# A change to a kernel

A Trainium2 kernel in raw Bass. Each change is traced through the code before it is run; then its result is given, and at the end why.

## The inputs

From the reference program:

~~~python
kernel_name = 'mk_macaron_d1_jaxref_r8_874586'
_drawn_inputs = setup_inputs
def setup_inputs(seed: int=0):
    np.random.seed(seed)
    _w = jnp.asarray
    def _L0_attn_setup():
        import jax, jax.numpy as jnp
        import numpy as np
        B, T, C = (64, 32, 128)
        N_HEAD, HEAD_SIZE, KV_RANK = (16, 64, 128)
        BLOCK_SIZE = 32
        key = jax.random.key(seed)
        ks = jax.random.split(key, 5)
        HD = N_HEAD * HEAD_SIZE
        def init(k, shape):
            fan_in = shape[0]
            bound = 1.0 / np.sqrt(fan_in)
            return jax.random.uniform(k, shape, jnp.float32, -bound, bound)
        return {'x': jax.random.normal(ks[0], (B, T, C), jnp.float32), 'w_kv_down': init(ks[1], (C, KV_RANK)), 'w_kv_up': init(ks[2], (KV_RANK, 2 * HD)), 'w_q': init(ks[3], (C, HD)), 'w_out': init(ks[4], (HD, C))}
    _L0_attn_in = _L0_attn_setup()
    def _L0_ffn_setup():
        import jax, jax.numpy as jnp
        import numpy as np
        D_MODEL = 128
        HIDDEN = 512
        NUM_EXPERTS = 8
        TOP_K = 2
        NUM_SHARED = 2
        def _gelu(x):
            return jax.nn.gelu(x, approximate=False)
        key = jax.random.key(seed)
        ks = jax.random.split(key, 12)
        s = 0.02
        return {'x': jax.random.normal(ks[0], (2, 256, D_MODEL), dtype=jnp.float32), 'rW': jax.random.normal(ks[1], (D_MODEL, NUM_EXPERTS), dtype=jnp.float32) * s, 'rb': jnp.zeros((NUM_EXPERTS,), dtype=jnp.float32), 'W1': jax.random.normal(ks[2], (NUM_EXPERTS, D_MODEL, HIDDEN), dtype=jnp.float32) * s, 'b1': jnp.zeros((NUM_EXPERTS, HIDDEN), dtype=jnp.float32), 'W2': jax.random.normal(ks[3], (NUM_EXPERTS, HIDDEN, D_MODEL), dtype=jnp.float32) * s, 'b2': jnp.zeros((NUM_EXPERTS, D_MODEL), dtype=jnp.float32), 'sW1': jax.random.normal(ks[4], (NUM_SHARED, D_MODEL, HIDDEN), dtype=jnp.float32) * s, 'sb1': jnp.zeros((NUM_SHARED, HIDDEN), dtype=jnp.float32), 'sW2': jax.random.normal(ks[5], (NUM_SHARED, HIDDEN, D_MODEL), dtype=jnp.float32) * s, 'sb2': jnp.zeros((NUM_SHARED, D_MODEL), dtype=jnp.float32)}
    _L0_ffn_in = _L0_ffn_setup()
    _d = {'L0_attn_x': _L0_attn_in['x'], 'L0_attn_w_kv_down': _L0_attn_in['w_kv_down'], 'L0_attn_w_kv_up': _L0_attn_in['w_kv_up'], 'L0_attn_w_q': _L0_attn_in['w_q'], 'L0_attn_w_out': _L0_attn_in['w_out'], 'L0_ffn_rW': _L0_ffn_in['rW'], 'L0_ffn_rb': _L0_ffn_in['rb'], 'L0_ffn_W1': _L0_ffn_in['W1'], 'L0_ffn_b1': _L0_ffn_in['b1'], 'L0_ffn_W2': _L0_ffn_in['W2'], 'L0_ffn_b2': _L0_ffn_in['b2'], 'L0_ffn_sW1': _L0_ffn_in['sW1'], 'L0_ffn_sb1': _L0_ffn_in['sb1'], 'L0_ffn_sW2': _L0_ffn_in['sW2'], 'L0_ffn_sb2': _L0_ffn_in['sb2']}
    _x0 = _d['L0_attn_x']
    _d['L0_attn_x'] = jax.random.normal(jax.random.fold_in(jax.random.key(seed), 1), (1, 2048, 128), dtype=_x0.dtype)
    del _x0
    return _d
def setup_inputs(seed=0):
    import zlib
    import numpy as np
    out = dict(_drawn_inputs(seed))
    spreads = {'L0_ffn_rb': (0.0, 0.1),
     'L0_ffn_b1': (0.0, 0.465),
     'L0_ffn_b2': (0.0, 0.1),
     'L0_ffn_sb1': (0.0, 0.472),
     'L0_ffn_sb2': (0.0, 0.1)}
    factors = {'L0_attn_w_kv_down': 3.661,
     'L0_attn_w_kv_up': 3.688,
     'L0_attn_w_q': 8.0,
     'L0_attn_w_out': 3.715}
    for name, (base, spread) in spreads.items():
        noise = np.random.default_rng([zlib.crc32(name.encode()), seed]).standard_normal(out[name].shape)
        drawn = base * np.exp(spread * noise) if base else spread * noise
        out[name] = jnp.asarray(drawn.astype(out[name].dtype))
    for name, factor in factors.items():
        out[name] = (out[name] * factor).astype(out[name].dtype)
    return out
~~~

## The kernel

This version passes the check below. Parts that the changes do not touch are left out, as marked.

~~~python
from contextlib import ExitStack
import numpy as np
import concourse.bass as bass
from concourse import mybir
F32 = mybir.dt.float32
F32R = mybir.dt.float32r
BF16 = mybir.dt.bfloat16
ALU = mybir.AluOpType
ACT = mybir.ActivationFunctionType
AX = mybir.AxisListType
P = 128
BANK = 512
# ... lines 13 to 15 left out
GQ = BANK // P
# ... lines 17 to 20 left out
def macaron_kernel(nc, x, w_kv_down, w_kv_up, w_q, w_out, rW, rb, W1, b1, W2, b2, sW1, sb1, sW2, sb2, out):
    T, C = x.shape[1], x.shape[2]
    TILES = T // P
    GROUPS = T // BANK
    HD = w_q.shape[1]
    DH = 64
    PAIRS = HD // (2 * DH)
    E, _, HID = W1.shape
    S = sW1.shape[0]
    ALL = E + S
    HT = HID // P
    SCALE = float(DH) ** -0.5
    STEPS = head_steps(TILES)
    NS = len(STEPS)
    CHUNKS = max_chunks(TILES)
# ... lines 36 to 47 stand in the diff
        def sem(name):
            return ctx.enter_context(nc.semaphore(name))
        bank = [ctx.enter_context(nc.psum_tensor(f"bank{i}", [P, BANK], F32)) for i in range(8)]
        resid = sb("resid", [P, TILES, P])
        xn = sb("xn", [P, TILES, P])
        latT = xn[:].rearrange("p a c -> p (a c)")
        xnT = sb("xnT", [P, T])
# ... lines 55 to 61 stand in the diff
        b1T = sb("b1T", [P, ALL, HT])
        b2_sb = sb("b2_sb", [E, P])
        sb2_all = sb("sb2_all", [P, S, P])
        rw_sb = sb("rw_sb", [P, E])
        rb_all = sb("rb_all", [P, E])
# ... lines 67 to 73 stand in the diff
        ident = sb("ident", [P, P])
        ident_b = sb("ident_b", [P, P], BF16)
        mask_qk = sb("mask_qk", [P, P], BF16)
# ... lines 77 to 103 stand in the diff
        w1_loaded = sem("w1_loaded")
        w2_loaded = sem("w2_loaded")
        pool_passed = sem("pool_passed")
        pool_step, consts_ready = sem("pool_step"), sem("consts_ready")
        dve_step = sem("dve_step")
        var_ready, rstd_ready, xn_ready = sem("var_ready"), sem("rstd_ready"), sem("xn_ready")
        xnT_mm, xnT_copied, xnT_split = sem("xnT_mm"), sem("xnT_copied"), sem("xnT_split")
        w1_hi_ready, w1_lo_ready = sem("w1_hi_ready"), sem("w1_lo_ready")
        gate_mm, gap_ready, gap_exp = sem("gate_mm"), sem("gap_ready"), sem("gap_exp")
        gate_ready, wT_mm, wT_copied, bias_mm = sem("gate_ready"), sem("wT_mm"), sem("wT_copied"), sem("bias_mm")
        b1_mm, b1T_ready = sem("b1_mm"), sem("b1T_ready")
        bias_read, rows_split, recip_done = (
            sem("bias_read"), sem("rows_split"), sem("recip_done"))
        h_mm, gelu_done, y_mm, y_added = sem("h_mm"), sem("gelu_done"), sem("y_mm"), sem("y_added")
        lat_mm, lat_copied = sem("lat_mm"), sem("lat_copied")
        wpair_loaded, wo_loaded = sem("wpair_loaded"), sem("wo_loaded")
        proj_mm, staged = sem("proj_mm"), sem("staged")
# ... lines 121 to 130 stand in the diff
        block = ctx.enter_context(nc.Block())
        @block.sync
        def _(sp):
            sp.dma_start(resid[:], x_tok).then_inc(x_loaded, 16)
            sp.dma_start(rw_sb[:], rW).then_inc(small_loaded, 16)
            sp.dma_start(rb_all[:], rb.rearrange("(a e) -> a e", a=1).broadcast_to([P, E])).then_inc(small_loaded, 16)
            sp.dma_start(b1_rows[0:E * HT, :], b1.rearrange("e (h p) -> (e h) p", p=P)).then_inc(small_loaded, 16)
            sp.dma_start(b1_rows[E * HT:ALL * HT, :], sb1.rearrange("e (h p) -> (e h) p", p=P)).then_inc(small_loaded, 16)
            for e in range(ALL):
                src = W1[e] if e < E else sW1[e - E]
                sp.dma_start(w1_raw(e), src).then_inc(w1_loaded, 16)
            for s in range(S):
                sp.dma_start(sb2_all[:, s, :], sb2[s:s + 1, :].broadcast_to([P, P])).then_inc(small_loaded, 16)
            sp.dma_start(b2_sb[:], b2).then_inc(small_loaded, 16)
            sp.dma_start(wdown[:], w_kv_down).then_inc(small_loaded, 16)
            for e in range(ALL):
                src = W2[e] if e < E else sW2[e - E]
# ... lines 148 to 162 stand in the diff
                sp.dma_start(q_hi_m[h][DH:DH + 1, :].bitcast(F32), max_hi[:].bitcast(F32)).then_inc(rows_loaded, 16)
                sp.dma_start(q_hi_m[h][DH + 1:DH + 2, :].bitcast(F32), max_lo[:].bitcast(F32)).then_inc(rows_loaded, 16)
# ... lines 165 to 182 stand in the diff
            sp.dma_start(out_tok, resid[:]).then_inc(out_stored, 16)
            sp.wait_ge(out_stored, 16)
        @block.gpsimd
        def _(pool):
            pool.memset(ident[:], 0.0).then_inc(pool_step, 1)
            pool.memset(mask_qk[:], 0.0).then_inc(pool_step, 1)
            pool.memset(mask_kq[:], 0.0).then_inc(pool_step, 1)
            pool.memset(minus_half[:], -0.5).then_inc(pool_step, 1)
            pool.wait_ge(pool_step, 4)
            pool.affine_select(out=ident[:], in_=ident[:], compare_op=ALU.not_equal, fill=1.0, base=0,
                               pattern=[[-1, P]], channel_multiplier=1).then_inc(pool_step, 1)
            pool.affine_select(out=mask_qk[:], in_=mask_qk[:], compare_op=ALU.is_ge, fill=NEG, base=0,
                               pattern=[[-1, P]], channel_multiplier=1).then_inc(pool_step, 1)
            pool.affine_select(out=mask_kq[:], in_=mask_kq[:], compare_op=ALU.is_ge, fill=NEG, base=0,
                               pattern=[[1, P]], channel_multiplier=-1).then_inc(pool_step, 1)
# ... lines 198 to 246 stand in the diff
                    act.activation(xnT[:, g * BANK:(g + 1) * BANK], bank[g][:], ACT.Copy).then_inc(xnT_copied, 1)
            def ffn(f):
                copy_xnT(2 * f)
                if f == 0:
                    for e in range(ALL):
# ... lines 252 to 258 stand in the diff
                act.wait_ge(b1T_ready, 1)
                with act.Fori(0, GROUPS) as g:
                    for e in range(ALL):
                        y_at = (f * GROUPS + g) * ALL + e
                        act.wait_ge(y_mm, y_at - 2 + 1 + CR_Y)
                        for ht in range(HT):
                            act.wait_ge(h_mm, y_at * HT + ht + 1)
                            act.activation(hbuf[:, e % 2 * HT + ht, :], bank[ht][:], ACT.Gelu,
                                           bias=b1T[:, e, ht:ht + 1]).then_inc(gelu_done, 1)
            ffn(0)
            copy_xnT(1)
# ... lines 270 to 294 stand in the diff
                    act.wait_ge(st_mm, 2 * NS * p + n + 1)
# ... lines 296 to 315 stand in the diff
            step = [0]
            def link(ins):
                step[0] += 1
                ins.then_inc(dve_step, 1)
# ... lines 320 to 324 left out
            def norm(n):
# ... lines 326 to 331 left out
                dve.tensor_scalar(stat[:, 3, :], stat[:, 1, :], 1.0 / C, EPS, ALU.mult, ALU.add).then_inc(var_ready, 1)
                dve.wait_ge(rstd_ready, n + 1)
                dve.tensor_tensor(xn[:], xn[:], over_channels(stat[:, 4, :]), ALU.mult).then_inc(xn_ready, 1)
            def split_xnT(n):
                dve.wait_ge(xnT_copied, GROUPS * (n + 1))
                link(dve.tensor_copy(xnT_hi[:], xnT[:]))
                dve.tensor_tensor(xnT_lo[:], xnT[:], xnT_hi[:].bitcast(F32), ALU.subtract).then_inc(xnT_split, 1)
            def ffn(f):
                norm(2 * f)
                split_xnT(2 * f)
                if f == 0:
                    for e in range(ALL):
# ... lines 344 to 350 stand in the diff
                rev_b = rev[:].rearrange("p (o e) -> p o e", o=1).broadcast_to([P, TILES, E])
                link(dve.tensor_tensor(gate[:, G], gates, rb_b, ALU.add))
                for src, best, onehot in ((G, 1, OH1), (G2, 2, OH2)):
                    if src == G2:
                        link(dve.scalar_tensor_tensor(out=gate[:, G2], in0=gate[:, OH1], scalar=-BIG,
                                                      in1=gate[:, G], op0=ALU.mult, op1=ALU.add))
                    link(dve.reduce_max(stat[:, best, :], gate[:, src], axis=AX.X))
                    link(dve.tensor_tensor(gate[:, EQ], gate[:, src], over_experts(stat[:, best, :]), ALU.is_equal))
                    link(dve.tensor_tensor(gate[:, KEY], gate[:, EQ], rev_b, ALU.mult))
                    link(dve.reduce_max(stat[:, 5, :], gate[:, KEY], axis=AX.X))
# ... lines 361 to 367 stand in the diff
                link(dve.tensor_tensor(stat[:, 2, :], ex, stat[:, 1, :], ALU.mult))
                link(dve.tensor_tensor(gate[:, EQ], gate[:, OH1], over_experts(stat[:, 1, :]), ALU.mult))
                link(dve.tensor_tensor(gate[:, KEY], gate[:, OH2], over_experts(stat[:, 2, :]), ALU.mult))
                dve.tensor_tensor(gate[:, W], gate[:, EQ], gate[:, KEY], ALU.add).then_inc(gate_ready, 1)
                if f == 0:
                    dve.wait_ge(b1_mm, 1)
                    dve.tensor_copy(b1T[:].rearrange("p e h -> p (e h)"), bank[5][:, 0:ALL * HT]).then_inc(b1T_ready, 1)
# ... lines 375 to 379 left out
                for g in range(GROUPS):
                    dve.wait_ge(bias_mm, GROUPS * f + g + 1)
                    part = resid_flat[:, g * BANK:(g + 1) * BANK]
                    dve.tensor_tensor(part, bank[6 + g % 2][:], part, ALU.add).then_inc(bias_read, 1)
                dve.wait_ge(bias_read, GROUPS * (f + 1))
                dve.wait_ge(gate_ready, f + 1)
                with dve.Fori(0, GROUPS) as g:
                    for e in range(ALL):
# ... lines 388 to 390 left out
                        for t in range(GQ):
                            part = resid[:, bass.ds(g * GQ + t, 1), :].rearrange("p o c -> p (o c)")
                            weight = 0.5 / S if e >= E else \
                                gate[:, W, bass.ds(g * GQ + t, 1), e:e + 1].rearrange("p o e -> p (o e)")
                            ins = dve.scalar_tensor_tensor(
                                out=part, in0=bank[6 + e % 2][:, t * P:(t + 1) * P], scalar=weight, in1=part,
                                op0=ALU.mult, op1=ALU.add)
# ... lines 398 to 404 stand in the diff
            dve.wait_ge(consts_ready, 1)
# ... lines 406 to 420 stand in the diff
                dve.wait_ge(mx_mm, MU * n + c + 1)
                dve.reduce_max(max_part[:, i, part:part + 1], max_bank(h, c)[:, 0:width], axis=AX.X)\
                   .then_inc(mx_read, 1)
            def reduce_last(n):
                dve.wait_ge(mx_read, MU * n + NC + CR_MX)
                dve.reduce_max(max_q[:], max_part[:], axis=AX.X).then_inc(max_ready, 1)
            def split_rows(h, n, first=False):
                src = max_bank(h, NC)[0:TILES, 0:P]
                dve.wait_ge(mx_mm, MU * n + NC + 1)
                if not first:
                    dve.wait_ge(rows_loaded, 32 * n)
                dve.tensor_copy(max_hi[:], src).then_inc(rows_split, 1)
                dve.wait_ge(rows_split, n + 1)
# ... lines 434 to 466 stand in the diff
                        if s == MAX_SLOT[here]:
# ... lines 468 to 484 stand in the diff
            pe.sem_inc(y_mm, CR_Y)
            pe.sem_inc(pv_mm, CR_PV)
            def three_pass(dst, l_hi, l_lo, r_hi, r_lo):
                pe.matmul(dst, l_hi, r_hi, start=True, stop=False)
                pe.matmul(dst, l_hi, r_lo, start=False, stop=False)
                return pe.matmul(dst, l_lo, r_hi, start=False, stop=True)
            def transpose_xn(n):
                pe.wait_ge(xn_ready, n + 1)
                for g in range(GROUPS):
                    for t in range(GQ):
                        ins = pe.transpose(bank[g][:, t * P:(t + 1) * P], xn[:, g * GQ + t, :], ident[:])
                    ins.then_inc(xnT_mm, 1)
            def ffn(f):
                transpose_xn(2 * f)
                pe.wait_ge(xnT_copied, GROUPS * (2 * f + 1))
                if f == 0:
                    pe.wait_ge(small_loaded, 16 * (6 + S))
                    pe.transpose(bank[5][:, 0:ALL * HT], b1_rows, ident[0:ALL * HT, 0:ALL * HT]).then_inc(b1_mm, 1)
                for t in range(TILES):
                    ins = pe.matmul(bank[4][:, t * E:(t + 1) * E], xnT[:, t * P:(t + 1) * P], rw_sb[:],
# ... lines 505 to 507 left out
                for g in range(GROUPS):
                    for t in range(GQ):
                        ins = pe.transpose(bank[g][0:E, t * P:(t + 1) * P], gate[:, 6, g * GQ + t, :], ident[:])
                    ins.then_inc(wT_mm, 1)
                pe.wait_ge(wT_copied, GROUPS * (f + 1))
                for g in range(GROUPS):
                    if g >= 2:
                        pe.wait_ge(bias_read, GROUPS * f + g - 1)
                    for t in range(GQ):
                        tile = g * GQ + t
                        ins = pe.matmul(bank[6 + g % 2][:, t * P:(t + 1) * P], wT[:, tile * P:(tile + 1) * P],
# ... lines 519 to 525 left out
                def second_layer(g, e):
# ... lines 527 to 529 left out
                    for t in range(GQ):
                        for ht in range(HT):
                            ins = pe.matmul(bank[6 + e % 2][:, t * P:(t + 1) * P],
# ... lines 533 to 535 left out
                with pe.Fori(0, GROUPS) as g:
                    x_hi = xnT_hi[:, bass.ds(g * BANK, BANK)]
                    x_lo = xnT_lo[:, bass.ds(g * BANK, BANK)]
                    for e in range(ALL):
                        for ht in range(HT):
                            at = ((f * GROUPS + g) * ALL + e) * HT + ht
                            pe.wait_ge(gelu_done, at - HT + 1 + CR_GELU)
                            cols = slice(ht * P, (ht + 1) * P)
# ... lines 544 to 548 left out
            pe.wait_ge(consts_ready, 1)
            ffn(0)
            transpose_xn(1)
            pe.wait_ge(xnT_copied, 2 * GROUPS)
            pe.wait_ge(y_added, GROUPS * ALL + CR_YA)
            for g in range(GROUPS):
                pe.matmul(bank[4 + g][:], wdown[:], xnT[:, g * BANK:(g + 1) * BANK], start=True, stop=True)\
# ... lines 556 to 573 stand in the diff
                lo, hi = HALF[h]
                width = min(BANK, (i + 1) * P - part * BANK)
                diagonal = part == i // GQ
                dst = max_bank(h, c)
                pe.wait_ge(mx_read, MU * n + c - 2 + 1 + CR_MX)
                ins = pe.matmul(dst[:, 0:width], q_both[h][lo:hi, i * P:(i + 1) * P],
                                k_hi2[h][lo:hi, part * BANK:part * BANK + width], start=True, stop=not diagonal)
                if diagonal:
                    ins = pe.matmul(dst[:, width - P:width], ident_b[:], mask_qk[:], start=False, stop=True)
                ins.then_inc(mx_mm, 1)
            def max_transpose(h, n):
# ... lines 585 to 595 stand in the diff
            def scores(p, n):
                head, s = n // NS, n % NS
                h = "AB"[head]
                g, j = STEPS[s]
                at = max(GQ * g, j)
                width = (GQ * g + GQ - at) * P
                keys, queries = slice(j * P, (j + 1) * P), slice(at * P, at * P + width)
                diagonal = j >= GQ * g
# ... lines 604 to 610 stand in the diff
                pe.matmul(dst[:, 0:width], k_hi2[h][:, keys], q_both[h][:, queries], start=True, stop=False)
                ins = pe.matmul(dst[:, 0:width], k_lo_1[h][:, keys], q_hi_m[h][:, queries],
                                start=False, stop=not diagonal)
                if diagonal:
                    ins = pe.matmul(dst[:, 0:P], ident_b[:], mask_kq[:], start=False, stop=True)
                ins.then_inc(st_mm, 1)
            def weigh(p, n):
                head, s = n // NS, n % NS
                g, j = STEPS[s]
# ... lines 620 to 686 stand in the diff
        "L0_ffn_sW2", "L0_ffn_sb2"]
def kernel(**inputs):
    import concourse.bacc as _bacc
    from concourse.bass_utils import run_bass_kernel_spmd as _run
# ... lines 691 to 701 left out
~~~

## The check

Each version is built for the chip and then run in the instruction-level simulator with its race detector on. The run must end, and the outputs must be finite and agree with the reference within bounds. A version can fail by a data race, a semaphore race, a deadlock, NaN or inf, wrong values, a read of memory that it has not written, or a refusal by the build. The simulator fills memory that was never written with NaN and refuses most reads of bytes that still belong to an earlier tile.

## Change 1, to the kernel above

~~~diff
--- before.py
+++ after.py
@@ -36,12 +36,19 @@
     NC = len(CHUNKS)
     MU = NC + 1
     assert C == P and TILES % GQ == 0 and NS % 4 == 0 and TILES * E == P
-    UNIT_END = {STEPS.index((g, GQ * g + GQ - 1)): g for g in range(GROUPS)}
-    CHUNK_FROM = {"A": 6, "B": 12}
-    MAX_SLOT = {k: v + NC // 2 + 1 for k, v in CHUNK_FROM.items()}
+    UNIT_LAST = [STEPS.index((g, GQ * g + GQ - 1)) for g in range(GROUPS)]
+    def unit_ended(n):
+        head, s = n // NS, n % NS
+        return GROUPS * head + UNIT_LAST.index(s) if s in UNIT_LAST else None
+    PIECES = 2 * (T // BANK)
+    PIECE_SLOTS = {"A": [[2 * i, 2 * i + 1] for i in range(PIECES // 2)], "B": [[i] for i in range(PIECES)]}
+    PROJ = PIECES + T // BANK
+    CHUNK_FROM = {"A": 5, "B": 9}
+    MAX_SLOT = {k: v + NC // 2 for k, v in CHUNK_FROM.items()}
     ROW_SLOT = {k: v + 1 for k, v in MAX_SLOT.items()}
-    OUT_T = {13: 0, 15: 1, 27: 2}
-    NORM_LAG = 2
+    COPY_LAG = 2
+    ROUNDS = 2
+    RT = GQ // ROUNDS
     with ExitStack() as ctx:
         def sb(name, shape, dt=F32):
             return ctx.enter_context(nc.sbuf_tensor(name, shape, dt))
@@ -55,7 +62,7 @@
         xnT_hi = sb("xnT_hi", [P, T], F32R)
         xnT_lo = sb("xnT_lo", [P, T], F32R)
         qk_stage = sb("qk_stage", [P, 2, T])
-        ypair = sb("ypair", [P, TILES, P])
+        w1_rest = sb("w1_rest", [P, TILES, P])
         w1_hi = sb("w1_hi", [P, ALL, HID], F32R)
         w1_lo = sb("w1_lo", [P, ALL, HID], F32R)
         w2 = sb("w2", [P, ALL, HT, P])
@@ -67,7 +74,7 @@
         hbuf = sb("hbuf", [P, 2 * HT, BANK])
         b1_rows = hbuf[0:ALL * HT, 2 * HT - 1, 0:P]
         stat = sb("stat", [P, 6, TILES])
-        gate = sb("gate", [P, 8, TILES, E])
+        gate = sb("gate", [P, 7, TILES, E])
         rev = sb("rev", [P, E])
         wT = latT[0:E, :]
         minus_half = sb("minus_half", [P, TILES])
@@ -77,27 +84,27 @@
         mask_kq = sb("mask_kq", [P, P], BF16)
         wdown = sb("wdown", [P, P])
         wpair = sb("wpair", [P, 3, P])
-        wo_pair = sb("wo_pair", [P, P])
+        wo_sum = {h: sb(f"wo_sum_{h}", [DH + 1, C + 1]) for h in "AB"}
         q_both = {"A": xnT_hi, "B": sb("q_both_B", [P, T], F32R)}
         q_hi_m = {h: sb(f"q_hi_m_{h}", [DH + 2, T], F32R) for h in "AB"}
         k_hi2 = {"A": xnT_lo, "B": sb("k_hi2_B", [P, T], F32R)}
         k_lo_1 = {h: sb(f"k_lo_1_{h}", [DH + 2, T], F32R) for h in "AB"}
         v_one = {h: sb(f"v_one_{h}", [P, TILES, DH + 1]) for h in "AB"}
-        v_stage = hbuf[:, 5:7, :].rearrange("p a (b d) -> p (a b) d", d=DH)
+        v_stage = hbuf[:, 6:8, :].rearrange("p a (b d) -> p (a b) d", d=DH)
         prob = hbuf[:, 0:4, :]
-        yT = hbuf[:, 4, :]
+        oT = hbuf[0:DH + 1, 4:6, :]
         max_part = sb("max_part", [P, TILES, GROUPS])
         max_q = sb("max_q", [P, TILES])
         max_hi = sb("max_hi", [TILES, P], F32R)
         max_lo = sb("max_lo", [TILES, P], F32R)
-        recip = sb("recip", [P, 2, GQ])
+        recip = sb("recip", [P, 2, RT])
         HALF = {"A": (0, DH), "B": (DH, P)}
         OTHER = {"A": (DH, P), "B": (0, DH)}
         def w1_raw(e):
             if e < 2 * T // HID:
                 return qk_stage[:].rearrange("p a t -> p (a t)")[:, e * HID:(e + 1) * HID]
             e -= 2 * T // HID
-            return ypair[:].rearrange("p a t -> p (a t)")[:, e * HID:(e + 1) * HID]
+            return w1_rest[:].rearrange("p a t -> p (a t)")[:, e * HID:(e + 1) * HID]
         def max_bank(h, use):
             return bank[4 + ("AB".index(h) * MU + use) % 2]
         x_loaded, small_loaded, out_stored = sem("x_loaded"), sem("small_loaded"), sem("out_stored")
@@ -121,10 +128,11 @@
         hi_ready, v_ready, lo_ready, dup_loaded = sem("hi_ready"), sem("v_ready"), sem("lo_ready"), sem("dup_loaded")
         mx_mm, mx_read, max_ready = sem("mx_mm"), sem("mx_read"), sem("max_ready")
         rows_ready, rows_loaded = sem("rows_ready"), sem("rows_loaded")
-        st_mm, exp_done, pv_mm, normed = sem("st_mm"), sem("exp_done"), sem("pv_mm"), sem("normed")
-        yT_mm, yT_copied, op_mm, op_added = sem("yT_mm"), sem("yT_copied"), sem("op_mm"), sem("op_added")
+        st_mm, exp_done, pv_mm, oT_copied = sem("st_mm"), sem("exp_done"), sem("pv_mm"), sem("oT_copied")
+        op_mm, op_added = sem("op_mm"), sem("op_added")
         CR_GELU, CR_Y, CR_YA = HT, 2, 2
         CR_ST, CR_PV, CR_O, CR_MX, CR_OP = 2, 4, 2, 2, 1
+        UNITS = 2 * GROUPS
         resid_flat = resid[:].rearrange("p a c -> p (a c)")
         x_tok = x.rearrange("o (a p) c -> p (o a) c", p=P)
         out_tok = out.rearrange("o (a p) c -> p (o a) c", p=P)
@@ -148,15 +156,14 @@
                 sp.dma_start(w2[:, e, :, :], src.rearrange("(h p) d -> p h d", p=P)).then_inc(w2_loaded, 16)
             def load_wpair(pair):
                 at = pair * P
-                sp.dma_start(wpair[:, 0, :], w_q[:, bass.ds(at, P)]).then_inc(wpair_loaded, 16)
-                sp.dma_start(wpair[:, 1, :], w_kv_up[:, bass.ds(at, P)]).then_inc(wpair_loaded, 16)
+                sp.dma_start(wpair[:, 1, :], w_q[:, bass.ds(at, P)]).then_inc(wpair_loaded, 16)
+                sp.dma_start(wpair[:, 0, :], w_kv_up[:, bass.ds(at, P)]).then_inc(wpair_loaded, 16)
                 sp.dma_start(wpair[:, 2, :], w_kv_up[:, bass.ds(at + HD, P)]).then_inc(wpair_loaded, 16)
             def duplicate(h, n):
                 lo, hi = HALF[h]
                 o_lo, o_hi = OTHER[h]
-                sp.wait_ge(hi_ready, 2 * n + 1)
+                sp.wait_ge(hi_ready, PIECES * n + PIECES)
                 sp.dma_start(k_hi2[h][o_lo:o_hi, :].bitcast(F32), k_hi2[h][lo:hi, :].bitcast(F32)).then_inc(dup_loaded, 16)
-                sp.wait_ge(hi_ready, 2 * n + 2)
                 sp.dma_start(q_hi_m[h][0:DH, :].bitcast(F32), q_both[h][lo:hi, :].bitcast(F32)).then_inc(dup_loaded, 16)
             def max_rows(h, n):
                 sp.wait_ge(rows_ready, n + 1)
@@ -165,18 +172,28 @@
             load_wpair(0)
             duplicate("A", 0)
             max_rows("A", 0)
-            def pair_body(p, last=False):
-                sp.wait_ge(op_added, GROUPS * p + CR_OP)
-                sp.dma_start(wo_pair[:], w_out[bass.ds(p * P, P), :]).then_inc(wo_loaded, 16)
+            def load_wo(h, p):
+                row = (2 * p + "AB".index(h)) * DH
+                sp.dma_start(wo_sum[h][0:DH, 0:C], w_out[bass.ds(row, DH), :]).then_inc(wo_loaded, 16)
+            def pair_body(p, first=False, last=False):
+                if first:
+                    sp.wait_ge(consts_ready, 1)
+                else:
+                    sp.wait_ge(op_mm, ROUNDS * (UNITS * p - GROUPS))
+                load_wo("A", p)
+                if not first:
+                    sp.wait_ge(op_mm, ROUNDS * UNITS * p)
+                load_wo("B", p)
                 if not last:
-                    sp.wait_ge(proj_mm, 12 * p + 12)
+                    sp.wait_ge(proj_mm, PROJ * p + PROJ)
                     load_wpair(p + 1)
                 duplicate("B", 2 * p + 1)
                 max_rows("B", 2 * p + 1)
                 if not last:
                     duplicate("A", 2 * p + 2)
                     max_rows("A", 2 * p + 2)
-            with sp.Fori(0, PAIRS - 1) as p:
+            pair_body(0, first=True)
+            with sp.Fori(1, PAIRS - 1) as p:
                 pair_body(p)
             pair_body(PAIRS - 1, last=True)
             sp.wait_ge(y_added, CR_YA + 2 * GROUPS * ALL)
@@ -198,49 +215,40 @@
             pool.wait_ge(pool_step, 7)
             for h in "AB":
                 pool.memset(k_lo_1[h][DH:DH + 2, :].bitcast(F32), -1.0).then_inc(pool_step, 1)
-                pool.wait_ge(pool_step, 8 + 2 * "AB".index(h))
+                pool.wait_ge(pool_step, 8 + 3 * "AB".index(h))
                 pool.memset(v_one[h][:, :, DH:DH + 1], 1.0).then_inc(pool_step, 1)
-                pool.wait_ge(pool_step, 9 + 2 * "AB".index(h))
+                pool.wait_ge(pool_step, 9 + 3 * "AB".index(h))
+                pool.memset(wo_sum[h][:], 0.0).then_inc(pool_step, 1)
+                pool.wait_ge(pool_step, 10 + 3 * "AB".index(h))
+            pool.wait_ge(pool_step, 13)
+            for h in "AB":
+                pool.memset(wo_sum[h][DH:DH + 1, C:C + 1], 1.0).then_inc(pool_step, 1)
+            pool.wait_ge(pool_step, 15)
             for e in range(E):
                 pool.memset(rev[:, e:e + 1], float(E - e)).then_inc(pool_step, 1)
-            pool.wait_ge(pool_step, 11 + E)
+            pool.wait_ge(pool_step, 15 + E)
             pool.tensor_copy(ident_b[:], ident[:]).then_inc(consts_ready, 1)
             def rstd(norm):
                 pool.wait_ge(var_ready, norm + 1)
                 pool.tensor_tensor(stat[:, 4, :], stat[:, 3, :], minus_half[:], ALU.pow).then_inc(rstd_ready, 1)
-            def split_hi(h, n, pair):
-                lo, hi = HALF[h]
-                pool.wait_ge(staged, 12 * pair + 8)
-                pool.sem_inc(pool_passed, 1)
-                pool.tensor_copy(k_hi2[h][lo:hi, :], qk_stage[lo:hi, 1, :]).then_inc(hi_ready, 1)
-                pool.wait_ge(hi_ready, 2 * n + 1)
-                pool.sem_inc(pool_passed, 1)
-                pool.tensor_copy(q_both[h][lo:hi, :], qk_stage[lo:hi, 0, :]).then_inc(hi_ready, 1)
-                pool.wait_ge(hi_ready, 2 * n + 2)
-                pool.sem_inc(pool_passed, 1)
             rstd(0)
             rstd(1)
-            split_hi("A", 0, 0)
-            def pair_body(p, last=False):
+            def pair_body(p):
                 pool.wait_ge(st_mm, 2 * NS * p + 1)
-                split_hi("B", 2 * p + 1, p)
                 pool.wait_ge(pv_mm, 2 * NS * p + CR_PV)
-                pool.wait_ge(staged, 12 * p + 12)
+                pool.wait_ge(staged, PROJ * p + PROJ)
                 pool.sem_inc(pool_passed, 1)
-                pool.tensor_copy(v_one["B"][:, :, 0:DH], v_stage[:]).then_inc(v_ready, 1)
+                pool.tensor_copy(v_one["B"][:, :, 0:DH], v_stage).then_inc(v_ready, 1)
                 pool.wait_ge(v_ready, p + 1)
                 pool.sem_inc(pool_passed, 1)
-                if not last:
-                    pool.wait_ge(st_mm, 2 * NS * p + NS)
-                    split_hi("A", 2 * p + 2, p + 1)
-            with pool.Fori(0, PAIRS - 1) as p:
+            with pool.Fori(0, PAIRS) as p:
                 pair_body(p)
-            pair_body(PAIRS - 1, last=True)
             rstd(2)
         @block.scalar
         def _(act):
             act.sem_inc(gelu_done, CR_GELU)
             act.sem_inc(exp_done, CR_ST)
+            act.sem_inc(oT_copied, CR_O)
             def copy_xnT(norm):
                 for g in range(GROUPS):
                     act.wait_ge(xnT_mm, GROUPS * norm + g + 1)
@@ -252,7 +260,7 @@
                         act.wait_ge(w1_loaded, 16 * ALL)
                         act.activation(w1_hi[:, e, :], w1_raw(e), ACT.Copy).then_inc(w1_hi_ready, 1)
                 act.wait_ge(gap_ready, f + 1)
-                act.activation(gate[:, 7, :, 0], stat[:, 0, :], ACT.Exp).then_inc(gap_exp, 1)
+                act.activation(gate[:, 4, :, 0], stat[:, 0, :], ACT.Exp).then_inc(gap_exp, 1)
                 for g in range(GROUPS):
                     act.wait_ge(wT_mm, GROUPS * f + g + 1)
                     act.activation(wT[:, g * BANK:(g + 1) * BANK], bank[g][0:E, :], ACT.Copy).then_inc(wT_copied, 1)
@@ -270,25 +278,34 @@
             for g in range(GROUPS):
                 act.wait_ge(lat_mm, g + 1)
                 act.activation(latT[:, g * BANK:(g + 1) * BANK], bank[4 + g][:], ACT.Copy).then_inc(lat_copied, 1)
+            def round_piece(h, m, src):
+                lo, hi = HALF[h]
+                dst = (k_hi2, q_both)[m % 2][h]
+                act.activation(dst[lo:hi, m // 2 * BANK:(m // 2 + 1) * BANK], src, ACT.Copy).then_inc(hi_ready, 1)
             def stage(pair, k):
-                act.wait_ge(proj_mm, 12 * pair + k + 1)
-                src = bank[6 + k % 2]
-                if k < 8:
-                    act.activation(qk_stage[:, k // 4, k % 4 * BANK:(k % 4 + 1) * BANK], src[:], ACT.Copy)\
+                act.wait_ge(proj_mm, PROJ * pair + k + 1)
+                if k < PIECES:
+                    lo, hi = HALF["A"]
+                    round_piece("A", k, bank[6][lo:hi, :])
+                    act.activation(qk_stage[:, k % 2, k // 2 * BANK:(k // 2 + 1) * BANK], bank[6][:], ACT.Copy)\
                        .then_inc(staged, 1)
                 else:
-                    tiles = slice(GQ * (k - 8), GQ * (k - 8) + GQ)
-                    v = src[:].rearrange("p (a d) -> p a d", a=GQ)
+                    tiles = slice(GQ * (k - PIECES), GQ * (k - PIECES) + GQ)
+                    v = bank[6][:].rearrange("p (a d) -> p a d", a=GQ)
                     act.activation(v_one["A"][:, tiles, 0:DH], v[:, :, 0:DH], ACT.Copy)
                     act.activation(v_stage[:, tiles, :], v[:, :, DH:P], ACT.Copy).then_inc(staged, 1)
-            for k in range(12):
+            for k in range(PROJ):
                 stage(0, k)
-            def copy_yT(p, g):
-                act.wait_ge(yT_mm, GROUPS * p + g + 1)
-                act.activation(yT, bank[6][:], ACT.Copy).then_inc(yT_copied, 1)
-            def pair_body(p, last=False):
+            def copy_oT(p, u, first=False):
+                unit = UNITS * p + u
+                last_step = NS * (u // GROUPS) + UNIT_LAST[u % GROUPS]
+                act.wait_ge(pv_mm, 2 * NS * p + last_step + 1 + CR_PV)
+                if not (first and u < 2):
+                    act.wait_ge(op_mm, ROUNDS * (unit - 1))
+                act.activation(oT[:, u % 2, :], bank[2 + u % 2][0:DH + 1, :], ACT.Copy).then_inc(oT_copied, 1)
+            def pair_body(p, first=False, last=False):
                 for n in range(2 * NS):
-                    s = n % NS
+                    s, head = n % NS, n // NS
                     g, j = STEPS[s]
                     at = max(GQ * g, j)
                     width = (GQ * g + GQ - at) * P
@@ -296,20 +313,24 @@
                     act.wait_ge(pv_mm, 2 * NS * p + n + 1)
                     act.activation(prob[:, n % 4, 0:width], bank[n % 2][:, 0:width], ACT.Exp, scale=SCALE)\
                        .then_inc(exp_done, 1)
-                    if n >= NS:
-                        if s < 12 and not last:
-                            if s == 0:
-                                act.wait_ge(hi_ready, 4 * p + 4)
-                                act.wait_ge(lo_ready, 4 * p + 4)
-                            if s == 8:
-                                act.wait_ge(v_ready, p + 1)
-                            stage(p + 1, s)
-                        if s in OUT_T:
-                            copy_yT(p, OUT_T[s])
-                copy_yT(p, GROUPS - 1)
-            with act.Fori(0, PAIRS - 1) as p:
+                    u = unit_ended(n - COPY_LAG)
+                    if u is not None and not (first and u < 0):
+                        copy_oT(p, u, first)
+                    if head == 0 and s < len(PIECE_SLOTS["A"]):
+                        for m in PIECE_SLOTS["A"][s]:
+                            lo, hi = HALF["B"]
+                            round_piece("B", m, qk_stage[lo:hi, m % 2, m // 2 * BANK:(m // 2 + 1) * BANK])
+                    if head == 1 and s < PROJ and not last:
+                        if s == 0:
+                            act.wait_ge(lo_ready, PIECES * (2 * p + 2))
+                        if s == PIECES:
+                            act.wait_ge(v_ready, p + 1)
+                        stage(p + 1, s)
+            pair_body(0, first=True)
+            with act.Fori(1, PAIRS - 1) as p:
                 pair_body(p)
             pair_body(PAIRS - 1, last=True)
+            copy_oT(PAIRS, -1)
             ffn(1)
         @block.vector
         def _(dve):
@@ -344,7 +365,7 @@
                         dve.wait_ge(w1_hi_ready, e + 1)
                         dve.tensor_tensor(w1_lo[:, e, :], w1_raw(e), w1_hi[:, e, :].bitcast(F32), ALU.subtract)\
                            .then_inc(w1_lo_ready, 1)
-                G, EQ, KEY, OH1, G2, OH2, W, TMP = range(8)
+                G, EQ, KEY, OH1, G2, OH2, W = range(7)
                 dve.wait_ge(gate_mm, f + 1)
                 gates = bank[4][:, 0:TILES * E].rearrange("p (a e) -> p a e", e=E)
                 rb_b = rb_all[:].rearrange("p (o e) -> p o e", o=1).broadcast_to([P, TILES, E])
@@ -361,7 +382,7 @@
                     link(dve.tensor_tensor(gate[:, onehot], gate[:, KEY], over_experts(stat[:, 5, :]), ALU.is_equal))
                 dve.tensor_tensor(stat[:, 0, :], stat[:, 2, :], stat[:, 1, :], ALU.subtract).then_inc(gap_ready, 1)
                 dve.wait_ge(gap_exp, f + 1)
-                ex = gate[:, TMP, :, 0]
+                ex = gate[:, G2, :, 0]
                 link(dve.tensor_scalar(stat[:, 3, :], ex, 1.0, None, ALU.add))
                 link(dve.reciprocal(stat[:, 5, :], stat[:, 3, :]))
                 link(dve.tensor_scalar(stat[:, 1, :], stat[:, 5, :], 0.5, None, ALU.mult))
@@ -398,7 +419,6 @@
                         ins.then_inc(y_added, 1)
                 dve.wait_ge(y_added, (f + 1) * GROUPS * ALL + CR_YA)
             dve.sem_inc(y_added, CR_YA)
-            dve.sem_inc(normed, CR_O)
             dve.sem_inc(mx_read, CR_MX)
             dve.sem_inc(op_added, CR_OP)
             dve.wait_ge(x_loaded, 16)
@@ -406,15 +426,14 @@
             ffn(0)
             norm(1)
             link(dve.memset(max_part[:], -BIG))
-            def split_lo(h, n):
+            def split_lo(h, n, m):
                 lo, hi = HALF[h]
-                o_lo, o_hi = OTHER[h]
-                dve.wait_ge(hi_ready, 2 * n + 1)
-                dve.tensor_tensor(k_lo_1[h][0:DH, :], qk_stage[lo:hi, 1, :], k_hi2[h][lo:hi, :].bitcast(F32),
-                                  ALU.subtract).then_inc(lo_ready, 1)
-                dve.wait_ge(hi_ready, 2 * n + 2)
-                dve.tensor_tensor(q_both[h][o_lo:o_hi, :], qk_stage[lo:hi, 0, :], q_both[h][lo:hi, :].bitcast(F32),
-                                  ALU.subtract).then_inc(lo_ready, 1)
+                o_lo, o_hi = (0, DH) if m % 2 == 0 else OTHER[h]
+                dst, rounded = ((k_lo_1, k_hi2), (q_both, q_both))[m % 2]
+                cols = slice(m // 2 * BANK, (m // 2 + 1) * BANK)
+                dve.wait_ge(hi_ready, PIECES * n + m + 1)
+                dve.tensor_tensor(dst[h][o_lo:o_hi, cols], qk_stage[lo:hi, m % 2, cols],
+                                  rounded[h][lo:hi, cols].bitcast(F32), ALU.subtract).then_inc(lo_ready, 1)
             def reduce_chunk(h, n, c):
                 i, part = CHUNKS[c]
                 width = min(BANK, (i + 1) * P - part * BANK)
@@ -434,33 +453,33 @@
                 dve.tensor_tensor(max_lo[:], src, max_hi[:].bitcast(F32), ALU.subtract).then_inc(mx_read, 1)
                 dve.wait_ge(mx_read, MU * n + MU + CR_MX)
                 dve.sem_inc(rows_ready, 1)
-            def normalise(p, head, g):
-                u = GROUPS * head + g
-                last_step = NS * head + STEPS.index((g, GQ * g + GQ - 1))
-                o = bank[2 + u % 2][:, 0:GQ * (DH + 1)].rearrange("p (a d) -> p a d", d=DH + 1)
-                dve.wait_ge(pv_mm, 2 * NS * p + last_step + 1 + CR_PV)
-                dve.reciprocal(recip[:, u % 2, :], o[:, :, DH]).then_inc(recip_done, 1)
-                dve.wait_ge(recip_done, 2 * GROUPS * p + u + 1)
-                r = recip[:, u % 2, :].rearrange("p (a o) -> p a o", o=1).broadcast_to([P, GQ, DH])
-                dve.tensor_tensor(ypair[:, GQ * g:GQ * g + GQ, DH * head:DH * head + DH], o[:, :, 0:DH], r, ALU.mult)\
-                   .then_inc(normed, 1)
-            def add_out(p, g):
-                dve.wait_ge(op_mm, GROUPS * p + g + 1)
-                part = resid_flat[:, g * BANK:(g + 1) * BANK]
-                dve.tensor_tensor(part, bank[7][:], part, ALU.add).then_inc(op_added, 1)
-            split_lo("A", 0)
+            def add_out(p, u, r):
+                rounds = ROUNDS * (UNITS * p + u) + r
+                dve.wait_ge(op_mm, rounds + 1)
+                dve.wait_ge(op_added, rounds + CR_OP)
+                o = bank[7][:, 0:RT * (C + 1)].rearrange("p (a d) -> p a d", d=C + 1)
+                dve.reciprocal(recip[:, r % 2, :], o[:, :, C]).then_inc(recip_done, 1)
+                dve.wait_ge(recip_done, rounds + 1)
+                for t in range(RT):
+                    part = resid[:, u % GROUPS * GQ + r * RT + t, :]
+                    ins = dve.scalar_tensor_tensor(out=part, in0=o[:, t, 0:C], scalar=recip[:, r % 2, t:t + 1],
+                                                   in1=part, op0=ALU.mult, op1=ALU.add)
+                ins.then_inc(op_added, 1)
+            for m in range(PIECES):
+                split_lo("A", 0, m)
             for c in range(NC):
                 reduce_chunk("A", 0, c)
             reduce_last(0)
             split_rows("A", 0, first=True)
-            def pair_body(p, last=False):
+            def pair_body(p, first=False, last=False):
                 for n in range(2 * NS):
                     s, head = n % NS, n // NS
                     here, nxt = "AB"[head], "BA"[head]
                     number = 2 * p + 1 + head
                     if not (last and head == 1):
-                        if s == (0, 8)[head]:
-                            split_lo(nxt, number)
+                        if s < len(PIECE_SLOTS[here]):
+                            for m in PIECE_SLOTS[here][s]:
+                                split_lo(nxt, number, m)
                         for c in range(2 * (s - CHUNK_FROM[here]), 2 * (s - CHUNK_FROM[here]) + 2):
                             if 0 <= c < NC:
                                 reduce_chunk(nxt, number, c)
@@ -468,17 +487,17 @@
                             reduce_last(number)
                         if s == ROW_SLOT[here]:
                             split_rows(nxt, number)
-                    ended = n - NORM_LAG
-                    if ended >= 0 and ended % NS in UNIT_END:
-                        normalise(p, ended // NS, UNIT_END[ended % NS])
-                    if head == 1 and s - 1 in OUT_T:
-                        add_out(p, OUT_T[s - 1])
-                normalise(p, 1, GROUPS - 1)
-                add_out(p, GROUPS - 1)
-            with dve.Fori(0, PAIRS - 1) as p:
+                    for r in range(ROUNDS):
+                        u = unit_ended(n - COPY_LAG - 1 - r)
+                        if u is not None and not (first and u < 0):
+                            add_out(p, u, r)
+            pair_body(0, first=True)
+            with dve.Fori(1, PAIRS - 1) as p:
                 pair_body(p)
             pair_body(PAIRS - 1, last=True)
-            dve.wait_ge(op_added, GROUPS * PAIRS + CR_OP)
+            for r in range(ROUNDS):
+                add_out(PAIRS, -1, r)
+            dve.wait_ge(op_added, ROUNDS * UNITS * PAIRS + CR_OP)
             ffn(1)
         @block.tensor
         def _(pe):
@@ -556,18 +575,19 @@
                   .then_inc(lat_mm, 1)
             pe.wait_ge(lat_copied, GROUPS)
             def project(pair, k):
-                dst = bank[6 + k % 2]
                 if k == 0:
                     pe.wait_ge(wpair_loaded, 48 * pair + 48)
-                if k < 8:
-                    src = xnT if k < 4 else latT
-                    pe.matmul(dst[:], wpair[:, k // 4, :], src[:, k % 4 * BANK:(k % 4 + 1) * BANK],
+                if not (k == 0 and isinstance(pair, int) and pair == 0):
+                    pe.wait_ge(staged, PROJ * pair + k)
+                if k < PIECES:
+                    src = latT if k % 2 == 0 else xnT
+                    pe.matmul(bank[6][:], wpair[:, k % 2, :], src[:, k // 2 * BANK:(k // 2 + 1) * BANK],
                               start=True, stop=True).then_inc(proj_mm, 1)
                 else:
                     for t in range(GQ):
-                        tile = GQ * (k - 8) + t
-                        ins = pe.matmul(dst[:, t * P:(t + 1) * P], latT[:, tile * P:(tile + 1) * P], wpair[:, 2, :],
-                                        start=True, stop=True)
+                        tile = GQ * (k - PIECES) + t
+                        ins = pe.matmul(bank[6][:, t * P:(t + 1) * P], latT[:, tile * P:(tile + 1) * P],
+                                        wpair[:, 2, :], start=True, stop=True)
                     ins.then_inc(proj_mm, 1)
             def max_chunk(h, n, c):
                 i, part = CHUNKS[c]
@@ -585,11 +605,9 @@
                 pe.wait_ge(max_ready, n + 1)
                 pe.wait_ge(mx_read, MU * n + NC - 2 + 1 + CR_MX)
                 pe.transpose(max_bank(h, NC)[0:TILES, 0:P], max_q[:], ident[:]).then_inc(mx_mm, 1)
-            for k in range(12):
-                if k >= 2:
-                    pe.wait_ge(staged, k - 1)
+            for k in range(PROJ):
                 project(0, k)
-            pe.wait_ge(hi_ready, 2)
+            pe.wait_ge(hi_ready, PIECES)
             for c in range(NC):
                 max_chunk("A", 0, c)
             max_transpose("A", 0)
@@ -604,7 +622,7 @@
                 dst = bank[n % 2]
                 if s == 0:
                     number = 2 * p + head
-                    pe.wait_ge(lo_ready, 2 * number + 2)
+                    pe.wait_ge(lo_ready, PIECES * (number + 1))
                     pe.wait_ge(dup_loaded, 32 * number + 32)
                     pe.wait_ge(rows_loaded, 32 * number + 32)
                 pe.wait_ge(exp_done, 2 * NS * p + n - 2 + 1 + CR_ST)
@@ -620,67 +638,57 @@
                 at = max(GQ * g, j)
                 u = GROUPS * head + g
                 if j == 0:
-                    pe.wait_ge(normed, 2 * GROUPS * p + u - 2 + 1 + CR_O)
-                if s == 0 and head == 1:
-                    pe.wait_ge(v_ready, p + 1)
-                if s == 0 and head == 0:
-                    pe.wait_ge(staged, 12 * p + 12)
+                    pe.wait_ge(oT_copied, UNITS * p + u - 2 + 1 + CR_O)
+                if s == 0:
+                    if head % 2 == 1:
+                        pe.wait_ge(v_ready, p + 1)
+                    else:
+                        pe.wait_ge(staged, PROJ * p + PROJ)
                 pe.wait_ge(exp_done, 2 * NS * p + n + 1 + CR_ST)
-                for i in range(at, GQ * g + GQ):
-                    t = i - GQ * g
-                    ins = pe.matmul(bank[2 + u % 2][:, t * (DH + 1):(t + 1) * (DH + 1)],
-                                    prob[:, n % 4, (i - at) * P:(i - at + 1) * P], v_one["AB"[head]][:, j, :],
-                                    start=j == 0 and t == 0, stop=j == i, skip_group_check=True)
-                ins.then_inc(pv_mm, 1)
-            def out_transpose(p, g):
-                pe.wait_ge(normed, 2 * GROUPS * p + GROUPS + g + 1 + CR_O)
-                for t in range(GQ):
-                    ins = pe.transpose(bank[6][:, t * P:(t + 1) * P], ypair[:, g * GQ + t, :], ident[:])
-                ins.then_inc(yT_mm, 1)
-            def out_project(p, g):
-                pe.wait_ge(yT_copied, GROUPS * p + g + 1)
-                pe.wait_ge(op_added, GROUPS * p + g + CR_OP)
-                for t in range(GQ):
-                    ins = pe.matmul(bank[7][:, t * P:(t + 1) * P], yT[:, t * P:(t + 1) * P], wo_pair[:],
+                pe.matmul(bank[2 + u % 2][0:DH + 1, (at - GQ * g) * P:BANK], v_one["AB"[head % 2]][:, j, :],
+                          prob[:, n % 4, 0:(GQ * g + GQ - at) * P],
+                          start=j == 0, stop=j == GQ * g + GQ - 1).then_inc(pv_mm, 1)
+            def out_project(p, u, r):
+                unit = UNITS * p + u
+                pe.wait_ge(oT_copied, unit + 1 + CR_O)
+                pe.wait_ge(op_added, ROUNDS * unit + r + CR_OP)
+                h = "AB"[u // GROUPS % 2]
+                if u % GROUPS == 0:
+                    pe.wait_ge(wo_loaded, 16 * (2 * p + u // GROUPS + 1))
+                for t in range(RT):
+                    cols = slice((r * RT + t) * P, (r * RT + t + 1) * P)
+                    ins = pe.matmul(bank[7][:, t * (C + 1):(t + 1) * (C + 1)], oT[:, u % 2, cols], wo_sum[h][:],
                                     start=True, stop=True)
                 ins.then_inc(op_mm, 1)
-            def pair_body(p, last=False):
+            def pair_body(p, first=False, last=False):
                 for n in range(2 * NS):
                     s, head = n % NS, n // NS
                     here, nxt = "AB"[head], "BA"[head]
                     number = 2 * p + 1 + head
                     scores(p, n)
                     if not (last and head == 1):
-                        if head == 1 and s < 12:
-                            if s == 1:
-                                pe.wait_ge(op_added, GROUPS * p + CR_OP)
-                            if s >= 2:
-                                pe.wait_ge(staged, 12 * p + 12 + s - 1)
+                        if head == 1 and s < PROJ:
                             project(p + 1, s)
                         if s == CHUNK_FROM[here]:
-                            pe.wait_ge(hi_ready, 2 * number + 2)
+                            pe.wait_ge(hi_ready, PIECES * (number + 1))
                         for c in range(2 * (s - CHUNK_FROM[here]), 2 * (s - CHUNK_FROM[here]) + 2):
                             if 0 <= c < NC:
                                 max_chunk(nxt, number, c)
                         if s == ROW_SLOT[here]:
                             max_transpose(nxt, number)
-                    if n >= 1:
+                    if not (first and n == 0):
                         weigh(p, n - 1)
-                    if head == 1:
-                        if s == 13:
-                            if not last:
-                                pe.wait_ge(staged, 12 * p + 24)
-                            pe.wait_ge(wo_loaded, 16 * p + 16)
-                        if s in OUT_T:
-                            out_transpose(p, OUT_T[s])
-                        if s - 1 in OUT_T:
-                            out_project(p, OUT_T[s - 1])
-                weigh(p, 2 * NS - 1)
-                out_transpose(p, GROUPS - 1)
-                out_project(p, GROUPS - 1)
-            with pe.Fori(0, PAIRS - 1) as p:
+                    for r in range(ROUNDS):
+                        u = unit_ended(n - COPY_LAG - 1 - r)
+                        if u is not None and not (first and u < 0):
+                            out_project(p, u, r)
+            pair_body(0, first=True)
+            with pe.Fori(1, PAIRS - 1) as p:
                 pair_body(p)
             pair_body(PAIRS - 1, last=True)
+            weigh(PAIRS, -1)
+            for r in range(ROUNDS):
+                out_project(PAIRS, -1, r)
             ffn(1)
 _INS = ["L0_attn_x", "L0_attn_w_kv_down", "L0_attn_w_kv_up", "L0_attn_w_q", "L0_attn_w_out", "L0_ffn_rW",
         "L0_ffn_rb", "L0_ffn_W1", "L0_ffn_b1", "L0_ffn_W2", "L0_ffn_b2", "L0_ffn_sW1", "L0_ffn_sb1",
~~~

### Trace

1. The diff, hunk by hunk.
- Constants: `UNIT_LAST`, `unit_ended`, `PIECES`, `PIECE_SLOTS`, `PROJ`, `CHUNK_FROM`, `COPY_LAG`, `ROUNDS`, `RT`.
- Buffers: `ypair` becomes `w1_rest`; `gate` has 7 planes; `wo_pair` becomes `wo_sum` [65,129] per head; `v_stage` is hbuf 6:8, `oT` is hbuf 4:6 on 65 partitions; `recip` shrinks.
- Semaphores: `normed`, `yT_mm`, `yT_copied` go; `oT_copied` comes.
- SP: wpair slots 0 and 1 swap; `duplicate` waits for 8 `hi_ready` counts; `load_wo` per head; pair 0 peeled.
- Pool: `wo_sum` memsets; `split_hi` removed.
- ACT: `round_piece`, interleaved `stage`, `copy_oT`, later pieces for head B.
- DVE: `split_lo` per piece, `add_out` with reciprocal; `normalise` removed.
- PE: projection through bank 6 only, transposed PV into banks 2 and 3, `out_project` into bank 7.

2. Sizes: TILES=16, GROUPS=4, PAIRS=8, ALL=10, HT=4, PIECES=8, PROJ=12, UNITS=8, RT=2. `head_steps` and `max_chunks` are not printed. Forty steps and forty chunks follow if every causal (group, key tile) and (tile, part) appears once; the checks below that use step numbers assume NS=40 and groups in order.

3. Pool counts: 7 before the loop; head A takes 8, 9, 10, head B takes 11, 12, 13 (waits 8+3, 9+3, 10+3). Two ones make 15, eight `rev` memsets make 23, the value of `15 + E`. `wo_sum[h][DH:DH + 1, C:C + 1]` starts at partition 64 and follows the zero memsets by the wait at 13. SP waits `consts_ready` before the first `load_wo`. Counts agree.

4. Gate plane 4: does Exp overwrite G2 while DVE still reads it? `gap_ready` follows the second best/onehot pass, which contains the last G2 reads, and DVE reads `ex` only after `gap_exp`. Closed.

5. PV and output. `weigh` with K=128 keys, stationary [128,65], moving up to 512 columns: output [65, columns] in one bank. At j=0, `at` is 4g, so the start matmul covers all 512 columns. At p, n=0, `weigh(p, -1)`: head −1, s=39, u=−1, bank 3, prob slot 3, `"AB"[1]`, exp_done 80p+2; each matches step 79 of the previous pair. `copy_oT(p, -1)` waits pv_mm 80p+4, which is 80p weighs plus credit 4. `out_project` writes 2×129=258 columns, below 512. `op_mm` before reusing an `oT` slot: 2(unit−1) counts both rounds of unit−2. Start of unit u waits oT_copied 8p+u+1, i.e. unit u−2 copied with credit 2. All line up.

6. `load_wo("A", p)` waits op_mm 2(8p−4): all of head A's units of pair p−1. `load_wo("B", p)` waits 16p: all units of pair p−1. PE waits wo_loaded 16(2p+1), then 16(2p+2). SP issues B only after A's consumers have moved on, and B of the previous pair was awaited by PE before. No overwrite.

7. Bank 6: project k waits `staged >= 12*pair + k`, so copy k−1 has finished. The round of piece k−1 reads the bank earlier on ACT, whose queue the Trainium skill calls strict FIFO, and the `staged` increment is on the later activation. First trip, pair 0, k=0: bank 6 last held the latent, read before `lat_copied` reaches 4. Ordered.

8. Removed `split_hi`: its waits were `staged >= 12*pair + 8`, then chained `hi_ready`. Formerly `hi_ready` came from Pool after that `staged` wait, so a DVE wait on `hi_ready` also implied that all eight qk_stage copies had landed. What now supplies that ordering?

In `stage`, for k<8, ACT issues
`round_piece("A", k, bank[6][lo:hi, :])`, whose activation carries `.then_inc(hi_ready, 1)`, and only after it
`act.activation(qk_stage[:, k % 2, k // 2 * BANK:...], bank[6][:], ACT.Copy).then_inc(staged, 1)`.

DVE does `dve.wait_ge(hi_ready, PIECES * n + m + 1)` and then reads `qk_stage[lo:hi, m % 2, cols]` and `rounded[h][lo:hi, cols]`.

9. Run it: prologue, n=0, m=0. ACT gets proj_mm 1, rounds bank 6 partitions 0:64 into `k_hi2["A"][0:64, 0:512]`, hi_ready=1. Then the copy into `qk_stage[:, 0, 0:512]` starts; staged becomes 1 at its end. DVE, waiting for hi_ready ≥ 1, is released before that copy finishes and reads `qk_stage[0:64, 0, 0:512]`, the very bytes the copy writes. Does some other DVE wait cover it? `split_lo` has one wait; before the loop stand `norm(1)` and a memset of `max_part`. No DVE line printed waits on `staged`. Piece m=1 waits hi_ready 2, which follows copy 0 but not copy 1. Last piece m=7 waits 8; copy 7 is still behind it. So each piece's copy is exactly one increment too late.

The same occurs in a middle trip: p=3, head 1, s=0, `stage(4, 0)` and `split_lo("A", 8, 0)` with hi_ready 65.

10. Could it be only apparent, since the bytes hold something written? At m=0 `qk_stage` holds raw W1, loaded through `w1_raw`, so the stale read is initialised and finite. It is an unordered ACT write against a DVE read of the same SBUF bytes.

11. Head B: `round_piece("B", m, qk_stage[lo:hi, ...])` reads staging copied in an earlier phase, and its hi_ready comes after those copies in ACT's FIFO. DVE is therefore ordered there. Overwriting of qk_stage for the next pair waits `lo_ready >= 8(2p+2)`, all B pieces of pair p. Only the A path is open.

12. WAR on destinations: ACT at head 1, s=0 has waited st_mm 80p+41, so all head A scores are done before `k_hi2["A"]` is rewritten; duplicates and DVE follow hi_ready. v_stage rewriting at s=8 waits v_ready p+1. Pool's V copy waits pv_mm 80p+4, past the previous B weighs. Ordered.

13. Progress: PE project s follows scores n and needs stage s−1, issued by ACT in its previous trip; ACT stage s needs project s, which precedes weigh n−1 on PE. ACT's exp n needs only weigh n−4. No cycle appears.

14. Ranking: the missing order between the `qk_stage` copy and `split_lo("A", …)` exists on every schedule and is met in the prologue, before any attention step. Stale values would follow, but the race detector meets the access first. The forecast is a data race.

Verdict before the run: it fails with a data race (chance of passing: 4 in 100).

### Result

The version failed with a data race.

~~~text
RaceCondition: Single-core race (core 0)
READ(qk_stage) without proper synchronization with prior op WRITE(qk_stage) which is Activation instruction #189, but this READ is only synchronized with Activation instructions through #188.
Prior Instruction I-555 : ACT Activation out=[dt.float32@qk_stage_set:[[4096, 128], [1, 512]]] in=[dt.float32@bank6_set:[[512, 128], [1, 512]], 0, 1, 0] func=ActivationFunctionType.Copy  update:S[staged]++1
Current Instruction I-2395 : DVE TensorTensor wait:S[hi_ready]>=1 out=[dt.float32r@k_lo_1_A_set:[[2048, 64], [1, 512]]] in=[dt.float32@qk_stage_set:[[4096, 64], [1, 512]], dt.float32@xnT_lo_set:[[2048, 64], [1, 512]]] op=AluOpType.subtract  update:S[lo_ready]++1
~~~

## Trying a fix

Step 9 found it: ACT's #188 is the `hi_ready` rounding, #189 the `staged` copy, and DVE's wait for 1 covers only #188. `split_lo` needs `staged` too; reordering ACT would free bank 6 early. Similarly, `wo_loaded` at 16(2p+1) can count head B's increments.

~~~diff
--- before.py
+++ after.py
@@ -433,4 +433,6 @@
                 cols = slice(m // 2 * BANK, (m // 2 + 1) * BANK)
                 dve.wait_ge(hi_ready, PIECES * n + m + 1)
+                if h == "A":
+                    dve.wait_ge(staged, PROJ // 2 * n + m + 1)
                 dve.tensor_tensor(dst[h][o_lo:o_hi, cols], qk_stage[lo:hi, m % 2, cols],
                                   rounded[h][lo:hi, cols].bitcast(F32), ALU.subtract).then_inc(lo_ready, 1)
@@ -654,6 +656,6 @@
                 pe.wait_ge(op_added, ROUNDS * unit + r + CR_OP)
                 h = "AB"[u // GROUPS % 2]
-                if u % GROUPS == 0:
-                    pe.wait_ge(wo_loaded, 16 * (2 * p + u // GROUPS + 1))
+                if u == 0:
+                    pe.wait_ge(wo_loaded, 16 * (2 * p + 2))
                 for t in range(RT):
                     cols = slice((r * RT + t) * P, (r * RT + t + 1) * P)
~~~

For head A, n is twice the pair, so 6n + m + 1 equals 12·pair + m + 1, exactly copy m. ACT issues that copy directly after the rounding, so no wait cycle appears. PE now waits for both `wo_sum` loads; SP's load B needs only `op_mm` 16p, reached before unit 0, and the next load A comes after this wait. The remaining risk is another ordering fault in the large rewrite, hidden by the first. Chance of passing: 84 in 100.

The patched version passed the check.

The pass confirms that the added `staged` wait cures the race: each head A piece now waits for its own copy. The `wo_loaded` hunk was not tested alone, so the run proves neither its need nor its effect; it makes unit 0 wait for head B's load as well. The patched version was not run on a chip.

## Why change 1 failed

The rule is in the message and the Trainium skill's PSUM page: an update attached to an engine instruction marks that instruction's completion, so it says nothing of the next one.

Before the change, Pool waited for `staged, 12 * pair + 8` before its `split_hi` copies raised `hi_ready`, so that semaphore implied complete staging.

A chip could subtract from stale or half-written staging (not run).

The trace in hindsight. The forecast of a data race was right. Steps 8 and 9 decided it, and both hold.

Step 6 is false in "SP issues B only after A's consumers have moved on". For p = 0 both `load_wo` calls are issued after the single `consts_ready` wait. Both raise `wo_loaded`, so PE's wait for 16 could be met by a mix of both DMAs' increments. In later pairs, too, nothing on SP awaits A's load before B's. The Trainium skill's DMA page warns of this sharing. No run reported this fault; the patched version waits for both loads before unit 0.

Step 2 inferred 40 steps and 40 chunks from unprinted helpers. The first run settles only the doubt about `qk_stage`; the pass came with both hunks in place.

To carry over. When a rounding or copy moves to another engine and a relay block goes, list every wait that the relay's semaphore implied, and check that each consumer's waits cover the completion of the instruction that writes its operand. The increment may come from that instruction or from a later one ordered behind it, as on the head B path, but not from the one issued before it.
